# Reordering of the mask-resize and band-matrix prologue across the tensor and vector engines, with a new assignment of the two small PSUM banks and a reordered tail on the vector and pool engines

A Trainium2 kernel in raw Bass, reviewed for correctness before it was run.

## The reference

~~~python
import numpy as np
import jax
import jax.numpy as jnp
def _softmax(x, axis=-1):
    return jax.nn.softmax(x, axis=axis)
def _gelu(x):
    return jax.nn.gelu(x, approximate=True)
def _silu(x):
    return jax.nn.silu(x)
def _sigmoid(x):
    return jax.nn.sigmoid(x)
def _layernorm(x, axis=-1, eps=1e-05):
    m = jnp.mean(x, axis=axis, keepdims=True)
    v = jnp.var(x, axis=axis, keepdims=True)
    return (x - m) / jnp.sqrt(v + eps)
def _scatter_add(tgt, idx, src, axis=0):
    return tgt.at[idx].add(src)
def _segment_sum(src, seg, n):
    return jax.ops.segment_sum(src, seg, n)
kernel_name = 'mk_conv_preact_d2_conv_nchw256_r4_c5e8cd'
def setup_inputs(seed: int=0):
    np.random.seed(seed)
    _w = jnp.asarray
    def _rec_inputs():
        import jax
        import jax.numpy as jnp
        _gk = jax.random.key(seed)
        x = -0.0002023 + 1 * jax.random.normal(jax.random.fold_in(_gk, 1), (32, 64, 28, 28), jnp.float32)
        return x
    x = _rec_inputs()
    def _L0_conv_setup():
        import jax, jax.numpy as jnp
        import numpy as np
        PARALLEL = 4
        EPS = 1e-05
        @jax.custom_vjp
        def binarize(x):
            return jnp.sign(x)
        def _bin_fwd(x):
            return (jnp.sign(x), x)
        def _bin_bwd(x, g):
            return (g * (jnp.abs(x) <= 1.0).astype(g.dtype),)
        binarize.defvjp(_bin_fwd, _bin_bwd)
        def bconv3x3(x, w, groups, stride=1):
            return jax.lax.conv_general_dilated(binarize(x), binarize(w), window_strides=(stride, stride), padding=[(1, 1), (1, 1)], feature_group_count=groups, dimension_numbers=('NCHW', 'OIHW', 'NCHW'))
        def batchnorm(x, scale, bias, mean, var):
            inv = scale * jax.lax.rsqrt(var + EPS)
            return x * inv[None, :, None, None] + (bias - mean * inv)[None, :, None, None]
        key = jax.random.key(seed)
        ks = jax.random.split(key, 12)
        f32 = jnp.float32
        return {'x': jax.random.normal(ks[0], (32, 64, 28, 28), dtype=f32), 'w1': jax.random.normal(ks[1], (256, 64, 3, 3), dtype=f32), 'bn1_scale': jax.random.uniform(ks[2], (256,), dtype=f32), 'bn1_bias': jax.random.normal(ks[3], (256,), dtype=f32), 'bn1_mean': jax.random.normal(ks[4], (256,), dtype=f32), 'bn1_var': jax.random.uniform(ks[5], (256,), dtype=f32), 'w2': jax.random.normal(ks[6], (256, 64, 3, 3), dtype=f32), 'bn2_scale': jax.random.uniform(ks[7], (256,), dtype=f32), 'bn2_bias': jax.random.normal(ks[8], (256,), dtype=f32), 'bn2_mean': jax.random.normal(ks[9], (256,), dtype=f32), 'bn2_var': jax.random.uniform(ks[10], (256,), dtype=f32), 'lambdas': jax.random.uniform(ks[11], (4,), dtype=f32)}
    _L0_conv_all = _L0_conv_setup()
    _L0_conv_in = {k: v for k, v in _L0_conv_all.items() if k in ('w1', 'bn1_scale', 'bn1_bias', 'bn1_mean', 'bn1_var', 'w2', 'bn2_scale', 'bn2_bias', 'bn2_mean', 'bn2_var', 'lambdas')}
    del _L0_conv_all
    def _L1_conv_setup():
        import jax, jax.numpy as jnp
        import numpy as np
        SELECTED_CLASSES = 5
        EPS = 1e-05
        key = jax.random.key(seed)
        k1, k2, k3 = jax.random.split(key, 3)
        x = jax.random.normal(k1, (8, 64, 32, 32), dtype=jnp.float32)
        masks = jax.random.uniform(k2, (8, 128, 128), dtype=jnp.float32)
        conv_w = jax.random.normal(k3, (1, 3, 7, 7), dtype=jnp.float32) * 0.05
        in_gamma = jnp.ones((64,), dtype=jnp.float32)
        in_beta = jnp.zeros((64,), dtype=jnp.float32)
        return {'x': x, 'masks': masks, 'conv_w': conv_w, 'in_gamma': in_gamma, 'in_beta': in_beta}
    _L1_conv_all = _L1_conv_setup()
    _L1_conv_in = {k: v for k, v in _L1_conv_all.items() if k in ('masks', 'conv_w', 'in_gamma', 'in_beta')}
    del _L1_conv_all
    return {'x': x, 'L0_conv_w1': _L0_conv_in['w1'], 'L0_conv_bn1_scale': _L0_conv_in['bn1_scale'], 'L0_conv_bn1_bias': _L0_conv_in['bn1_bias'], 'L0_conv_bn1_mean': _L0_conv_in['bn1_mean'], 'L0_conv_bn1_var': _L0_conv_in['bn1_var'], 'L0_conv_w2': _L0_conv_in['w2'], 'L0_conv_bn2_scale': _L0_conv_in['bn2_scale'], 'L0_conv_bn2_bias': _L0_conv_in['bn2_bias'], 'L0_conv_bn2_mean': _L0_conv_in['bn2_mean'], 'L0_conv_bn2_var': _L0_conv_in['bn2_var'], 'L0_conv_lambdas': _L0_conv_in['lambdas'], 'L1_conv_masks': _L1_conv_in['masks'], 'L1_conv_conv_w': _L1_conv_in['conv_w'], 'L1_conv_in_gamma': _L1_conv_in['in_gamma'], 'L1_conv_in_beta': _L1_conv_in['in_beta']}
def reference(x, L0_conv_w1, L0_conv_bn1_scale, L0_conv_bn1_bias, L0_conv_bn1_mean, L0_conv_bn1_var, L0_conv_w2, L0_conv_bn2_scale, L0_conv_bn2_bias, L0_conv_bn2_mean, L0_conv_bn2_var, L0_conv_lambdas, L1_conv_masks, L1_conv_conv_w, L1_conv_in_gamma, L1_conv_in_beta):
    import jax
    import jax.numpy as jnp
    def _L0_conv_ref(x, w1, bn1_scale, bn1_bias, bn1_mean, bn1_var, w2, bn2_scale, bn2_bias, bn2_mean, bn2_var, lambdas):
        import jax, jax.numpy as jnp
        import numpy as np
        PARALLEL = 4
        EPS = 1e-05
        @jax.custom_vjp
        def binarize(x):
            return jnp.sign(x)
        def _bin_fwd(x):
            return (jnp.sign(x), x)
        def _bin_bwd(x, g):
            return (g * (jnp.abs(x) <= 1.0).astype(g.dtype),)
        binarize.defvjp(_bin_fwd, _bin_bwd)
        def bconv3x3(x, w, groups, stride=1):
            return jax.lax.conv_general_dilated(binarize(x), binarize(w), window_strides=(stride, stride), padding=[(1, 1), (1, 1)], feature_group_count=groups, dimension_numbers=('NCHW', 'OIHW', 'NCHW'))
        def batchnorm(x, scale, bias, mean, var):
            inv = scale * jax.lax.rsqrt(var + EPS)
            return x * inv[None, :, None, None] + (bias - mean * inv)[None, :, None, None]
        identity = x
        xr = jnp.tile(x, (1, PARALLEL, 1, 1))
        out = bconv3x3(xr, w1, groups=PARALLEL, stride=1)
        out = jax.nn.relu(batchnorm(out, bn1_scale, bn1_bias, bn1_mean, bn1_var))
        out = bconv3x3(out, w2, groups=PARALLEL, stride=1)
        out = batchnorm(out, bn2_scale, bn2_bias, bn2_mean, bn2_var)
        B, C, H, W = out.shape
        planes = C // PARALLEL
        out = out * jnp.repeat(lambdas, planes)[None, :, None, None]
        out = out.reshape(B, PARALLEL, planes, H, W).sum(axis=1)
        return jax.nn.relu(out + identity)
    def _L1_conv_ref(x, masks, conv_w, in_gamma, in_beta):
        import jax, jax.numpy as jnp
        import numpy as np
        SELECTED_CLASSES = 5
        EPS = 1e-05
        B, C, H, W = x.shape
        m = masks[:, None, :, :] if masks.ndim == 3 else masks
        m = jax.image.resize(m, (B, 1, H, H), method='bilinear')
        mid = x * m
        avg_out = jnp.mean(mid, axis=1, keepdims=True)
        max_out = jnp.max(mid, axis=1, keepdims=True)
        atten = jnp.concatenate([avg_out, max_out, m], axis=1)
        atten = jax.lax.conv_general_dilated(atten, conv_w, window_strides=(1, 1), padding=[(3, 3), (3, 3)], dimension_numbers=('NCHW', 'OIHW', 'NCHW'))
        atten = jax.nn.sigmoid(atten)
        out = mid * atten
        mu = jnp.mean(out, axis=(2, 3), keepdims=True)
        var = jnp.var(out, axis=(2, 3), keepdims=True)
        rn = (out - mu) * jax.lax.rsqrt(var + EPS)
        rn = rn * in_gamma[None, :, None, None] + in_beta[None, :, None, None]
        return jax.nn.relu(SELECTED_CLASSES * rn)
    def _gn(v, G=32, eps=1e-05):
        B_, C_, H_, W_ = v.shape
        g = v.reshape(B_, G, C_ // G, H_, W_)
        m = jnp.mean(g, axis=(2, 3, 4), keepdims=True)
        s = jnp.var(g, axis=(2, 3, 4), keepdims=True)
        return ((g - m) / jnp.sqrt(s + eps)).reshape(v.shape)
    def _ln_c(v, eps=1e-06):
        m = jnp.mean(v, axis=1, keepdims=True)
        s = jnp.var(v, axis=1, keepdims=True)
        return (v - m) / jnp.sqrt(s + eps)
    def _ln_t(v, eps=1e-05):
        m = jnp.mean(v, axis=-1, keepdims=True)
        s = jnp.var(v, axis=-1, keepdims=True)
        return (v - m) / jnp.sqrt(s + eps)
    def _to_tokens(v):
        B_, C_, H_, W_ = v.shape
        return v.reshape(B_, C_, H_ * W_).transpose(0, 2, 1)
    def _from_tokens(t, like):
        B_, C_, H_, W_ = like.shape
        return t.transpose(0, 2, 1).reshape(B_, C_, H_, W_)
    x = x + _L0_conv_ref(_gn(x), L0_conv_w1, L0_conv_bn1_scale, L0_conv_bn1_bias, L0_conv_bn1_mean, L0_conv_bn1_var, L0_conv_w2, L0_conv_bn2_scale, L0_conv_bn2_bias, L0_conv_bn2_mean, L0_conv_bn2_var, L0_conv_lambdas)
    x = x + _L1_conv_ref(_gn(x), L1_conv_masks, L1_conv_conv_w, L1_conv_in_gamma, L1_conv_in_beta)
    return x
_drawn_inputs = setup_inputs
def setup_inputs(seed=0):
    import zlib
    import numpy as np
    out = dict(_drawn_inputs(seed))
    spreads = {'L1_conv_in_gamma': (1.0, 0.2), 'L1_conv_in_beta': (0.0, 0.627)}
    factors = {'L1_conv_masks': 3.774}
    for name, (base, spread) in spreads.items():
        noise = np.random.default_rng([zlib.crc32(name.encode()), seed]).standard_normal(out[name].shape)
        drawn = base * np.exp(spread * noise) if base else spread * noise
        out[name] = jnp.asarray(drawn.astype(out[name].dtype))
    for name, factor in factors.items():
        out[name] = (out[name] * factor).astype(out[name].dtype)
    return out
~~~

## The kernel before

This version passed the check below.

Parts that the change does not touch are left out, as marked.

~~~python
from contextlib import ExitStack
import numpy as np
import concourse.bass as bass
from concourse import mybir
ALU = mybir.AluOpType
ACT = mybir.ActivationFunctionType
AX_X = mybir.AxisListType.X
F32 = mybir.dt.float32
BF16 = mybir.dt.bfloat16
F16 = mybir.dt.float16
P = 128
B, C, H, W = 32, 64, 28, 28
HW = H * W
HALF = HW // 2
RH = H // 2
NT = B // 2
G = 4
PW = W + 2
PAD = (H + 2) * PW
PADX = PAD + 32
KS = 5
CH = 4
CP = CH * W
NJ = H // CH
MB, MH, MW = 8, 128, 128
KW = 7
NCH = 3
EPS = 1e-5
ROUND = 1.5 * 2.0 ** 23
SHIFT = 2.0 ** 11
IMG = 2046.0
REACH = 600.0
SELECTED = 5.0
K_PAIR = 0
K_JOIN = K_PAIR + P
K_ROUND = K_JOIN + P
K_EPS = K_ROUND + 2
K_FIRST = K_EPS + 1
K_ID = K_FIRST
K_MEAN = K_ID + P
K_FOLD = K_MEAN + 2
K_SEL = K_FOLD + P
K_RH = K_SEL + 64
K_RW = K_RH + H
K_SCALE = K_RW + CH * CP
K_N = K_SCALE + 1
Q_SCALE, Q_BIAS, Q_MEAN, Q_VAR, Q_LAM, Q_GAMMA, Q_BETA, Q_N = 0, 4, 8, 12, 16, 18, 19, 20
LAST_SKEW = 7
STEPS = NT + LAST_SKEW
CLEARED = 5
CHAIN3 = 9
FIRST_LOOP = 10
# ... lines 53 to 65 left out
UNITS = ["c2_0", "c1_0", "c2_1", "join", "c1_1", "y"]
SKEW = {"join": 0, "c1": 1, "c2": 2, "y": 3}
# ... lines 68 to 80 left out
def build(nc, x, w1, w2, par, scale1, masks, att_w, cst, sel, out):
    x_v = x.rearrange("(t i) c h w -> t (i c) (h w)", i=2)
    out_v = out.rearrange("(t i) c h w -> t (i c) (h w)", i=2)
    m_dram = nc.dram_tensor("mask_rows", (B, HW), F32, kind="Internal").ap()
    a_dram = nc.dram_tensor("attention_rows", (B, HW), F32, kind="Internal").ap()
    m_group = m_dram.rearrange("(g b) (j n) -> g j b n", b=4, n=CP)
    a_group = a_dram.rearrange("(g b) (j n) -> g j b n", b=4, n=CP)
    ctx = ExitStack()
    with ctx:
        def sb(name, shape, dt):
            return ctx.enter_context(nc.sbuf_tensor(name, shape, dt))
        def sem(name):
            return ctx.enter_context(nc.semaphore(name))
        X = sb("X", [P, NT, HW], F32)
# ... lines 95 to 97 left out
        E = sb("E", [P, PADX], F16)
        R = sb("R", [P, 2, 2, PAD], F16)
# ... lines 100 to 104 left out
        RD = sb("RD", [P, 2, 2, 2, HW], F16)
# ... lines 106 to 108 left out
        att_b = sb("att_b", [P, 2, HW], F32)
        red = sb("red", [CP, NCH, NJ + 2, 4], F32)
        att_s = sb("att_s", [4 * NJ, CP], F32)
        bnst = sb("bnst", [P, 3, 2, 6], F32)
        mv1 = sb("mv1", [P, 2, 2], F32)
# ... lines 114 to 131 left out
        wa = sb("wa", [P, 2, 3, 64], BF16)
        cs = sb("cs", [P, K_N], F32)
        atw = sb("atw", [CH * KW, NCH * 3 * CH], F32)
        band = sb("band", [CP, NCH * 3 * CH, W], F32)
        prm = sb("prm", [P, Q_N], F32)
        pv = sb("pv", [P, 4], F32)
# ... lines 138 to 151 left out
        mhalf = sb("mhalf", [P, 4], F32)
        mh = sb("mh", [MW, MB, H], F32)
        mhw = sb("mhw", [CP, MB + 2, NJ], F32)
        mlo = sb("mlo", [CP, MB, NJ], F32)
        mT = sb("mT", [CP, B, NJ], F32)
        mR = sb("mR", [CP, 2, CP], F32)
        def late(t, n, rows=P):
            return o[0:rows, :, :].rearrange("p t n -> p (t n)")[:, t * HW:t * HW + n]
        w1f = late(4, KS * 2 * P)
        w2f = late(6, 2 * 9 * 64)
        mfull = late(8, MB * MW, MH).rearrange("p (b w) -> p b w", w=MW)
        selz = late(10, W * CP, CH * KW).rearrange("p (w n) -> p w n", n=CP)
        scale_f = late(15, 2 * P)
        w1s = ctx.enter_context(nc.sbuf_tensor("w1s", [P, KS, 2 * P], F16))
        scale_s = ctx.enter_context(nc.sbuf_tensor("scale_s", [P, 2 * P], F16))
        w2s = ctx.enter_context(nc.sbuf_tensor("w2s", [P, 2, 9, 64], BF16))
        big = [ctx.enter_context(nc.psum_tensor(f"big{i}", [P, 2, 512], F32)) for i in range(3)]
        small = [ctx.enter_context(nc.psum_tensor(f"small{i}", [P, 512], F32)) for i in range(2)]
        x_in = [sem(f"x_in{i}") for i in range(2)]
        w1_in, w2_in, par_in, cst_in, mask_in, att_in = (
            sem(n) for n in ("w1_in", "w2_in", "par_in", "cst_in", "mask_in", "att_in"))
        cst_rest = sem("cst_rest")
        w1_signs, w1_ready, join_ready = sem("w1_signs"), sem("w1_ready"), sem("join_ready")
        w2_signs, w2_ready, scale_in = sem("w2_signs"), sem("w2_ready"), sem("scale_in")
        cleared, prep, prep_pow, bn1_ready = sem("cleared"), sem("prep"), sem("prep_pow"), sem("bn1_ready")
        mix_ready, beta_ready, beta_sum = sem("mix_ready"), sem("beta_ready"), sem("beta_sum")
        mask_h, mask_hs, mask_hw, mask_mix, mask_turned, mask_rows = (
            sem(n) for n in ("mask_h", "mask_hs", "mask_hw", "mask_mix", "mask_turned", "mask_rows"))
        mask_stored, band_made, band_ready, half_ready = (
            sem(n) for n in ("mask_stored", "band_made", "band_ready", "half_ready"))
        stats1, stats2, stats3 = sem("stats1"), sem("stats2"), sem("stats3")
        local1, local2 = sem("local1"), sem("local2")
# ... lines 184 to 225 left out
        def _(sp):
# ... lines 227 to 281 left out
            for g in range(2):
                sp.wait_ge(mask_rows, g + 1)
                sp.dma_start(m_dram.rearrange("(g b) (j n) -> g (b j) n", g=2, n=CP)[g], mR[:, g, :])\
                  .then_inc(mask_stored, 16)
            sp.wait_ge(mask_stored, 32)
# ... lines 287 to 307 left out
        def _(pool):
# ... lines 309 to 322 left out
            def power1(a):
                if a.runs():
                    pool.wait_ge(var1, a.t + 1)
                    pool.tensor_tensor(r1[:, bass.ds(a.t, 1)], ve1[:, a.par:a.par + 1], mhalf[:, 0:1],
                                       ALU.pow).then_inc(rstd1, 1)
            def power2(a):
                if not a.runs():
                    return
# ... lines 331 to 335 left out
                waits_apart(pool, a, (rstd2, a.t + 1), (turned, a.t * 3 - 3))
                pool.tensor_scalar(diag[:, a.par, :], cs[:, K_ID:K_ID + P + 2], r2p[:, a.par:a.par + 1], 1.0,
                                   ALU.mult, ALU.mult).then_inc(diag_ready, 1)
                pool.tensor_copy(r2[:, bass.ds(a.t, 1)], r2p[:, a.par:a.par + 1]).then_inc(rstd2_kept, 1)
            def mask_column(a):
                if not a.runs():
                    return
                wait(pool, mask_mix, 8)
                wait(pool, att_done, a.half)
                pool.tensor_copy(red[:, 2, 1:NJ + 1, 2 * a.par:2 * a.par + 2].rearrange("p j b -> p b j"),
                                 mT[:, bass.ds(a.t * 2, 2), :])\
                    .then_inc(mask_col, 1)
            def add_x(a):
# ... lines 349 to 351 left out
            def scale3(a):
# ... lines 353 to 357 left out
                chain = [(tmp3[:, 1:2], tmp3[:, 0:1], tmp3[:, 0:1], ALU.mult),
                         (tmp3[:, 2:3], tmp3[:, 0:1], g5[:, 0:1], ALU.mult),
                         (tmp3[:, 3:4], mv3[:, a.par, 1:2], tmp3[:, 1:2], ALU.mult),
                         (tmp3[:, 4:5], tmp3[:, 3:4], cs[:, K_EPS:K_EPS + 1], ALU.add),
                         (tmp3[:, 5:6], tmp3[:, 4:5], mhalf[:, 0:1], ALU.pow),
                         (sc, tmp3[:, 5:6], tmp3[:, 2:3], ALU.mult),
# ... lines 364 to 367 left out
                    if n == 2:
                        pool.wait_ge(stats3, a.t * 3 + 3)
                    pool.tensor_tensor(dst, one, two, op).then_inc(steps3, 1)
            def step(h, j):
                add_x(Pair(h, j - 4))
                scale3(Pair(h, j - 7))
                power1(Pair(h, j))
                power2(Pair(h, j - 4))
                mask_column(Pair(h, j - 4))
                last_sum(pool, Pair(h, j - 7))
                attend(pool, Pair(h, j - 6))
            step(0, 0)
            clear_borders()
            pool.wait_ge(cst_rest, 16)
            pool.wait_ge(cleared, CLEARED)
            for k in range(1, FIRST_LOOP):
                step(k // 2, k % 2)
            with pool.Fori(FIRST_LOOP // 2, NT // 2) as h:
                step(h, 0)
                step(h, 1)
            step(NT // 2, 0)
            add_x(Pair(0, 13))
            add_x(Pair(0, 14))
            power2(Pair(0, 13))
            mask_column(Pair(0, 13))
            scale3(Pair(0, 10))
            last_sum(pool, Pair(0, 10))
            power2(Pair(0, 14))
            attend(pool, Pair(0, 11))
            mask_column(Pair(0, 14))
            scale3(Pair(0, 11))
            last_sum(pool, Pair(0, 11))
            power2(Pair(0, 15))
            mask_column(Pair(0, 15))
            attend(pool, Pair(0, 12))
            attend(pool, Pair(0, 13))
            scale3(Pair(0, 12))
            scale3(Pair(0, 13))
            last_sum(pool, Pair(0, 12))
            last_sum(pool, Pair(0, 13))
            scale3(Pair(0, 14))
            scale3(Pair(0, 15))
        @block.scalar
        def _(act):
            act.dma_start(prm[:, :], par).then_inc(par_in, 16)
            act.dma_start(cs[:, 0:K_FIRST], cst[:, 0:K_FIRST]).then_inc(cst_in, 16)
            act.dma_start(scale_f, scale1.partition_broadcast(P)).then_inc(scale_in, 16)
            act.dma_start(cs[:, K_FIRST:K_N], cst[:, K_FIRST:K_N]).then_inc(cst_rest, 16)
            act.dma_start(mfull, masks.rearrange("b h w -> h b w")).then_inc(mask_in, 16)
            act.dma_start(selz, sel).then_inc(att_in, 16)
            act.dma_start(atw[:, :], att_w).then_inc(att_in, 16)
            def sign_x(a):
                if not a.runs():
                    return
                act.wait_ge(mean1, a.t + 1)
                wait(act, joined, a.t)
                act.activation(signs[:, :], X[:, a.t, :], ACT.Sign, bias=nm1[:, a.par:a.par + 1]).then_inc(signed, 1)
            def pack_signs(a):
                if not a.runs():
                    return
                wait(act, cleared, 1)
                act.wait_ge(joined, a.t + 1)
                b = Pair(a.h, a.off - 1)
                if b.runs():
                    act.wait_ge(spread[b.par], (b.half + 1) * 32)
                for i in range(2):
                    first_at = PW + 1 + i * RH * PW
                    act.activation(E[:, first_at:first_at + RH * PW].rearrange("p (h w) -> p h w", w=PW)[:, :, 0:W],
                                   big[unit_slot("join")][:, i, 0:HALF].rearrange("p (h w) -> p h w", w=W),
                                   ACT.Copy).then_inc(packed, 1)
            def round_sums1(a, q):
# ... lines 439 to 442 left out
                act.activation(round1[:, :].rearrange("p (a n) -> p a n", a=2),
                               big[unit_slot(f"c1_{q}")][:, :, 0:HALF], ACT.Identity,
                               bias=cs[:, K_ROUND:K_ROUND + 1], scale=1.0 / IMG).then_inc(rounded1, 1)
                act.wait_ge(rounded1, a.t * 2 + q + 1)
                wait(act, gated, a.t * 4 + 2 * q - 2)
                act.activation(first[:, q, :], round1[:, :], ACT.Identity, bias=cs[:, K_ROUND + 1:K_ROUND + 2])\
                   .then_inc(whole1, 1)
            def round_sums2(a, i):
# ... lines 451 to 454 left out
                act.activation(round2[:, :].rearrange("p (a n) -> p a n", a=2),
                               big[unit_slot(f"c2_{i}")][:, :, 0:HALF], ACT.Identity,
                               bias=cs[:, K_ROUND:K_ROUND + 1]).then_inc(rounded2, 1)
                act.wait_ge(rounded2, a.t * 2 + i + 1)
                wait(act, y_done, a.t - 1)
                act.activation(RD[:, a.par, i, 0, :], round2[:, :], ACT.Identity,
                               bias=cs[:, K_ROUND + 1:K_ROUND + 2]).then_inc(whole2, 1)
            def start_sum(a):
                if not a.runs():
# ... lines 464 to 476 left out
            def sigmoid(a):
# ... lines 478 to 480 left out
                wait(act, att_stored, a.half * 16)
                act.activation(att_s[:, :], small[1][0:4 * NJ, 0:CP], ACT.Sigmoid).then_inc(sigm, 1)
            def last_relu(a):
                if not a.runs():
# ... lines 485 to 525 left out
        def _(dve):
# ... lines 527 to 531 left out
            def stats_x(a):
# ... lines 533 to 536 left out
                stats_of(a, 0, X[:, a.t, :], stats1, local1, mv1)
            def group_terms(a, n, mv, nm, ps, group, mean, chain, ve, var):
                dve.wait_ge(group, a.t + 1)
                dve.tensor_scalar(nm, ps[:, 0:1], -1.0, None, ALU.mult).then_inc(mean, 1)
                dve.tensor_scalar(tmp[:, n:n + 1], ps[:, 1:2], EPS, None, ALU.add).then_inc(chain, 1)
                dve.wait_ge(mean, a.t + 1)
                dve.tensor_tensor(dm[:, n:n + 1], mv[:, a.par, 0:1], nm, ALU.add).then_inc(chain, 1)
# ... lines 544 to 546 left out
            def terms1(a):
# ... lines 548 to 552 left out
                wait(dve, var1, a.t)
                group_terms(a, 0, mv1, nm1[:, a.par:a.par + 1], small[1], group1, mean1, steps1, ve1, var1)
            def make_bias1(a):
                if not a.runs():
# ... lines 557 to 587 left out
            def finish_block(a):
# ... lines 589 to 594 left out
                dve.tensor_tensor(both, y, both, ALU.add).then_inc(y_added, 1)
            def finish_last(a):
                finish_block(a)
                dve.wait_ge(y_added, a.t + 1)
                dve.wait_ge(x1_ready, a.t)
                dve.scalar_tensor_tensor(X[:, a.t, :], acc0[:, a.par, :], 0.0, X[:, a.t, :], ALU.max, ALU.add)\
                   .then_inc(x1_ready, 1)
            def stats_x1(a):
                if not a.runs():
                    return
                waits_apart(dve, a, (x1_ready, a.t + 1), (local2, a.t), (group2, a.t - 1), (var2, a.t - 1))
                stats_of(a, 1, X[:, a.t, :], stats2, local2, mv2)
            def terms2(a):
                if not a.runs():
                    return
                wait(dve, var2, a.t)
                wait(dve, rstd2, a.t - 1)
                group_terms(a, 1, mv2, nm2[:, bass.ds(a.t, 1)], small[0], group2, mean2, steps2, ve2, var2)
            def make_u(a):
                if not a.runs():
                    return
# ... lines 616 to 618 left out
                dve.scalar_tensor_tensor(u[:, a.par, :], X[:, a.t, :], nm2[:, bass.ds(a.t, 1)],
                                         mask_b[:, a.par, :], ALU.add, ALU.mult).then_inc(u_ready, 1)
            def reduce_chunks(a, n):
                if not a.runs():
                    return
                dve.wait_ge(turned, a.t * 3 + n + 1)
                wait(dve, att_done, a.half)
                j0, nj = 3 * n, min(3, NJ - 3 * n)
                ps = small[n % 2][0:CP, 0:nj * (P + 2)].rearrange("p (j m) -> p j m", m=P + 2)
                dst = [red[:, c, 1 + j0:1 + j0 + nj, 2 * a.par:2 * a.par + 2] for c in range(2)]
                dve.tensor_reduce(dst[1], ps[:, :, 0:P].rearrange("p j (i c) -> p j i c", i=2), AX_X, ALU.max)\
                   .then_inc(maxed, 1)
                dve.tensor_copy(dst[0], ps[:, :, P:P + 2]).then_inc(pooled, 1)
            def stats_o(a):
                if not a.runs():
                    return
# ... lines 635 to 639 left out
            def step(h, j):
                reduce_chunks(Pair(h, j - 5), 1)
                reduce_chunks(Pair(h, j - 5), 2)
                stats_x(Pair(h, j))
                stats_o(Pair(h, j - 7))
                terms1(Pair(h, j))
                stats_x1(Pair(h, j - 4))
                split_sums(Pair(h, j - 2), 0)
                make_bias1(Pair(h, j - 1))
                gates(Pair(h, j - 1), 0)
                terms2(Pair(h, j - 4))
                make_u(Pair(h, j - 4))
                split_sums(Pair(h, j - 2), 1)
                reduce_chunks(Pair(h, j - 4), 0)
                gates(Pair(h, j - 1), 1)
                finish_block(Pair(h, j - 3))
# ... lines 656 to 678 left out
            def sign_weights():
                dve.wait_ge(cst_in, 16)
                dve.tensor_copy(join_w[:, :], cs[:, K_JOIN:K_JOIN + P]).then_inc(join_ready, 1)
                dve.wait_ge(w1_signs, 2)
                for s in range(KS):
# ... lines 684 to 686 left out
                link(dve.tensor_tensor(kap[:, :], shf[:, 2:4], prm[:, Q_LAM:Q_LAM + 2], ALU.mult))
                dve.tensor_tensor(kaps[:, :], kap[:, 0:1], kap[:, 1:2], ALU.add).then_inc(beta_sum, 1)
                link(dve.tensor_tensor(alpha[:, 0:1], inv[:, 3:4], prm[:, Q_LAM + 1:Q_LAM + 2], ALU.mult))
                link(dve.tensor_scalar(alpha[:, 1:2], inv[:, 2:3], prm[:, Q_LAM:Q_LAM + 1], -SHIFT,
                                       ALU.mult, ALU.mult))
                link(dve.tensor_copy(part[:, 0, :], alpha[:, :]))
                link(dve.tensor_tensor(rest[:, 0, :], alpha[:, :], part[:, 0, :], ALU.subtract))
                link(dve.tensor_copy(part[:, 1, :], rest[:, 0, :]))
                link(dve.tensor_tensor(rest[:, 1, :], rest[:, 0, :], part[:, 1, :], ALU.subtract))
                link(dve.tensor_copy(part[:, 2, :], rest[:, 1, :]))
                link(dve.tensor_scalar(g5[:, :], prm[:, Q_GAMMA:Q_GAMMA + 2], SELECTED, None, ALU.mult))
            def mix_weights():
                for kind in range(2):
                    for n in range(3):
                        dve.tensor_scalar(wa[:, kind, n, :], cs[:, K_SEL:K_SEL + 64],
                                          part[:, n, kind:kind + 1], None, ALU.mult).then_inc(mix_ready, 1)
            def keep_beta():
                dve.wait_ge(beta_sum, 2)
                dve.tensor_copy(beta[:, :], small[0][:, 0:1]).then_inc(beta_ready, 1)
            def scale_w2():
                dve.wait_ge(w2_signs, 1)
                dve.tensor_scalar(w2t[:, :, :, :].rearrange("p q t o -> p (q t o)"),
                                  w2s[:, :, :, :].rearrange("p q t o -> p (q t o)"),
                                  cs[:, K_SCALE:K_SCALE + 1], None, ALU.mult).then_inc(w2_ready, 1)
            def keep_mask_h():
                dve.wait_ge(mask_h, 1)
                dve.tensor_copy(mh[:, :, :].rearrange("p b h -> p (b h)"), small[0][:, 0:MB * H])\
                   .then_inc(mask_hs, 1)
            def mask_work():
                dve.wait_ge(mask_hw, 1)
                ps = small[1][0:CP, 0:MB * NJ].rearrange("p (b j) -> p b j", j=NJ)
                dve.tensor_copy(mhw[:, 1:MB + 1, :], ps).then_inc(mask_hs, 1)
                dve.tensor_copy(mhw[:, 0, :], ps[:, 0, :]).then_inc(mask_hs, 1)
                dve.tensor_copy(mhw[:, MB + 1, :], ps[:, MB - 1, :]).then_inc(mask_hs, 1)
                dve.wait_ge(mask_hs, 4)
                n_r = B // MB
                m_v = mT[:, :, :].rearrange("p (b r) j -> p b r j", r=n_r)
                for r in range(n_r):
                    at = (r + 0.5) / n_r - 0.5
                    lo = 0 if at < 0 else 1
                    hi_w = at + 1 if at < 0 else at
                    dve.tensor_scalar(mlo[:, :, :], mhw[:, lo:lo + MB, :], 1.0 - hi_w, None, ALU.mult)\
                       .then_inc(mask_mix, 1)
                    dve.wait_ge(mask_mix, 2 * r + 1)
                    dve.scalar_tensor_tensor(m_v[:, :, r, :], mhw[:, lo + 1:lo + 1 + MB, :], hi_w, mlo[:, :, :],
                                             ALU.mult, ALU.add).then_inc(mask_mix, 1)
                    dve.wait_ge(mask_mix, 2 * r + 2)
            def keep_mask_rows():
                for g in range(2):
                    dve.wait_ge(mask_turned, g + 1)
                    dve.tensor_copy(mR[:, g, :], small[g][0:CP, 0:CP]).then_inc(mask_rows, 1)
            def keep_band(i):
                dve.wait_ge(band_made, i + 1)
                n = NCH * 3 * CH
                dve.tensor_copy(band[:, :, RH * i:RH * (i + 1)],
                                small[i][0:CP, 0:RH * n].rearrange("p (w c) -> p c w", c=n)).then_inc(band_ready, 1)
            dve.wait_ge(par_in, 16)
            dve.tensor_scalar(pv[:, :], prm[:, Q_VAR:Q_VAR + 4], EPS, None, ALU.add).then_inc(prep, 1)
            n_prep[0] += 1
            stats_x(Pair(0, 0))
            terms1(Pair(0, 0))
            sign_weights()
            stats_x(Pair(0, 1))
            terms1(Pair(0, 1))
            scales()
            thresholds()
            mix_scales()
            keep_mask_h()
            scale_w2()
            dve.wait_ge(cst_rest, 16)
            mix_weights()
            dve.wait_ge(cleared, CLEARED)
            gates(Pair(0, 0), 0)
            keep_beta()
            make_bias1(Pair(0, 0))
            mask_work()
            gates(Pair(0, 0), 1)
            keep_band(0)
            stats_x(Pair(0, 2))
            keep_mask_rows()
            terms1(Pair(0, 2))
            split_sums(Pair(0, 0), 0)
            make_bias1(Pair(0, 1))
            gates(Pair(0, 1), 0)
            split_sums(Pair(0, 0), 1)
            gates(Pair(0, 1), 1)
            keep_band(1)
            for k in range(3, FIRST_LOOP):
                step(k // 2, k % 2)
            with dve.Fori(FIRST_LOOP // 2, NT // 2) as h:
                step(h, 0)
                step(h, 1)
            step(NT // 2, 0)
            for stage, t, *unit in (
                    (reduce_chunks, 12, 1), (reduce_chunks, 12, 2), (stats_o, 10), (finish_block, 14), (stats_x1, 13),
                    (terms2, 13), (make_u, 13), (split_sums, 15, 0), (stats_x1, 14), (reduce_chunks, 13, 0),
                    (reduce_chunks, 13, 1), (reduce_chunks, 13, 2), (split_sums, 15, 1), (terms2, 14), (make_u, 14),
                    (finish_last, 15), (stats_o, 11), (reduce_chunks, 14, 0), (reduce_chunks, 14, 1),
                    (reduce_chunks, 14, 2), (stats_x1, 15), (terms2, 15), (make_u, 15), (reduce_chunks, 15, 0),
                    (reduce_chunks, 15, 1), (reduce_chunks, 15, 2), (stats_o, 12), (stats_o, 13)):
                stage(Pair(0, t), *unit)
            for t in (14, 15):
                attend(dve, Pair(0, t))
                stats_o(Pair(0, t))
            dve.wait_ge(fin_added, 14)
            for t in (14, 15):
                last_sum(dve, Pair(0, t))
        @block.tensor
        def _(pe):
            def group_stats(a, mv, local, ps, group):
                pe.wait_ge(local, a.t + 1)
                pe.matmul(ps[:, 0:2], cs[:, K_PAIR:K_PAIR + P], mv[:, a.par, :], start=True, stop=True)\
                  .then_inc(group, 1)
            def after_sigmoid(a):
                off = a.step - 5
                b = Pair(a.h, off if off % 2 else off - 1)
                if b.runs():
                    pe.wait_ge(sigm, b.half + 1)
            def stats_x(a):
                if not a.runs():
                    return
                b = Pair(a.h, a.off - 5)
                if b.runs():
                    pe.wait_ge(pooled, b.t * 3 + 2)
                wait(pe, var1, a.t)
                group_stats(a, mv1, local1, small[1], group1)
            def stats_x1(a):
                if not a.runs():
                    return
                b = Pair(a.h, a.off - 1)
                if b.runs():
                    pe.wait_ge(pooled, b.t * 3 + 3)
                group_stats(a, mv2, local2, small[0], group2)
            def free_big(name, h, j, freed=None):
                if freed:
# ... lines 822 to 837 left out
            def join(h, j):
# ... lines 839 to 845 left out
                for hh in range(2):
                    mm = pe.matmul(big[unit_slot("join")][:, hh, 0:HALF], join_w[:, :],
                                   signs[:, HALF * hh:HALF * (hh + 1)], start=True, stop=True)
                mm.then_inc(joined, 1)
            def window(row0, dy, dx, src):
                at = (row0 + dy) * PW + dx
                return bass.AP(src.tensor, src.offset + at, [list(src.ap[0]), [PW, RH], [1, W]])
            def conv1(h, j, q):
                a = Pair(h, j - SKEW["c1"])
# ... lines 855 to 860 left out
                for hh in range(2):
                    for s, (copy, dy, dx) in enumerate(taps):
                        mm = pe.matmul(acc[:, hh, 0:HALF], w1t[:, s, q * P:(q + 1) * P],
                                       window(RH * hh, dy, dx, R[:, a.par, copy, :]),
                                       start=(s == 0), stop=(s == KS - 1))
                mm.then_inc(conv1_done, 1)
            def conv2(h, j, i, between=lambda: None, freed=None):
                a = Pair(h, j - SKEW["c2"])
# ... lines 869 to 874 left out
                for hh in range(2):
                    if hh == 1:
                        between()
                    for t in range(9):
                        for q in range(2):
                            mm = pe.matmul(acc[64 * q:64 * q + 64, hh, 0:HALF], w2t[:, q, t, :],
                                           window(RH * hh, t // 3, t % 3, S2[:, a.par, i, q, :]),
                                           start=(t == 0), stop=(t == 8))
                mm.then_inc(conv2_done, 1)
            def mix(h, j, freed=None):
                a = Pair(h, j - SKEW["y"])
# ... lines 886 to 890 left out
                for hh in range(2):
                    for m in range(6):
                        for i in range(2):
                            mm = pe.matmul(acc[64 * i:64 * i + 64, hh, 0:HALF], wa[:, m // 3, m % 3, :],
                                           RD[:, a.par, i, m // 3, HALF * hh:HALF * (hh + 1)],
                                           start=(m == 0), stop=(m == 5))
                mm.then_inc(y_done, 1)
            def turn(a, n):
                if not a.runs():
# ... lines 900 to 909 left out
                else:
                    pe.wait_ge(pooled, a.t * 3 + 1)
                for j in range(3 * n, min(3 * n + 3, NJ)):
                    at = (j - 3 * n) * (P + 2)
                    mm = pe.matmul(small[n % 2][0:CP, at:at + P + 2], u[:, a.par, CP * j:CP * (j + 1)],
                                   diag[:, a.par, :], start=True, stop=True)
                mm.then_inc(turned, 1)
            def attention(a):
                if a.par == 0 or not a.runs():
# ... lines 919 to 924 left out
                for m in range(9):
                    c, dj = m // 3, m % 3
                    mm = pe.matmul(small[1][0:4 * NJ, 0:CP], red[:, c, dj:dj + NJ, :].rearrange("p j b -> p (j b)"),
                                   band[:, m * CH:(m + 1) * CH, :].rearrange("p k w -> p (k w)"),
                                   start=(m == 0), stop=(m == 8))
                mm.then_inc(att_done, 1)
            def step(h, j):
                def at(skew):
                    a = Pair(h, j - skew)
                    a.h, a.off, a.step = h, j - skew, j
                    return a
                conv2(h, j, 0)
                stats_x(at(0))
                conv1(h, j, 0)
                attention(at(5))
                conv2(h, j, 1, lambda: stats_x1(at(4)))
                join(h, j)
                conv1(h, j, 1)
                turn(at(4), 0)
                turn(at(4), 1)
                mix(h, j)
                turn(at(4), 2)
            def resize_mask():
                pe.wait_ge(mask_in, 16)
                for b in range(MB):
                    mm = pe.matmul(small[0][:, b * H:(b + 1) * H], mfull[:, b, :], cs[:, K_RH:K_RH + H],
                                   start=True, stop=True)
                mm.then_inc(mask_h, 1)
            def resize_mask_w():
                pe.wait_ge(mask_hs, 1)
                for k in range(CH):
                    mm = pe.matmul(small[1][0:CP, 0:MB * NJ], cs[:, K_RW + CP * k:K_RW + CP * (k + 1)],
                                   mh[:, :, k:H:CH], start=(k == 0), stop=(k == CH - 1))
                mm.then_inc(mask_hw, 1)
            def band_matrices(i):
                pe.wait_ge(att_in, 32)
                n = NCH * 3 * CH
                for w in range(RH):
                    mm = pe.matmul(small[i][0:CP, w * n:(w + 1) * n], selz[:, RH * i + w, :], atw[:, :],
                                   start=True, stop=True)
                mm.then_inc(band_made, 1)
            def turn_mask():
                pe.wait_ge(mask_mix, 8)
                for g in range(2):
                    pe.matmul(small[g][0:CP, 0:CP], mT[:, 16 * g:16 * g + 16, :].rearrange("p b j -> p (b j)"),
                              cs[0:CP, K_ID:K_ID + CP], start=True, stop=True).then_inc(mask_turned, 1)
            def pair(t, skew):
                a = Pair(0, t)
                a.step = t + skew
                return a
            pe.wait_ge(cst_in, 16)
            stats_x(pair(0, 0))
            join(0, 0)
            stats_x(pair(1, 0))
            pe.wait_ge(cst_rest, 16)
            resize_mask()
            pe.wait_ge(w1_ready, KS)
            conv1(0, 1, 0)
            join(0, 1)
            pe.wait_ge(mask_hs, 1)
            pe.wait_ge(beta_sum, 1)
            pe.matmul(small[0][:, 0:1], cs[:, K_FOLD:K_FOLD + P], kaps[:, :], start=True, stop=True)\
              .then_inc(beta_sum, 1)
            pe.wait_ge(var1, 2)
            resize_mask_w()
            conv1(0, 1, 1)
            pe.wait_ge(beta_ready, 1)
            band_matrices(0)
            pe.wait_ge(w2_ready, 1)
            conv2(0, 2, 0)
            pe.wait_ge(band_ready, 1)
            turn_mask()
            pe.wait_ge(mask_rows, 2)
            stats_x(pair(2, 0))
            conv1(0, 2, 0)
            conv2(0, 2, 1)
            join(0, 2)
            conv1(0, 2, 1)
            pe.wait_ge(var1, 3)
            band_matrices(1)
            pe.wait_ge(band_ready, 2)
            pe.wait_ge(mix_ready, 6)
            for k in range(3, FIRST_LOOP):
                step(k // 2, k % 2)
            with pe.Fori(FIRST_LOOP // 2, NT // 2) as h:
                step(h, 0)
                step(h, 1)
            step(NT // 2, 0)
            mix(0, 17, freed=(y_added, 14))
            conv2(0, 17, 0)
            stats_x1(pair(13, 4))
            conv2(0, 17, 1, freed=(y_added, 15))
            for n in range(3):
                turn(pair(13, 4), n)
            stats_x1(pair(14, 4))
            attention(pair(13, 5))
            mix(0, 18)
            for n in range(3):
                turn(pair(14, 4), n)
            stats_x1(pair(15, 4))
            for n in range(3):
                turn(pair(15, 4), n)
            attention(pair(15, 5))
def resize_weights(n_in, n_out):
    f = np.float32
    inv = f(1.0) / f(n_out / n_in)
    kernel = max(inv, f(1.0))
    at = (np.arange(n_out, dtype=f) + f(0.5)) * inv - f(0.5)
    w = np.maximum(f(0), f(1) - np.abs(at[None, :] - np.arange(n_in, dtype=f)[:, None]) / kernel)
    return (w / w.sum(axis=0, keepdims=True)).astype(f)
def constants():
    cst = np.zeros((P, K_N), np.float32)
    cst[:, K_ID:K_ID + P] = np.eye(P)
    ch = np.arange(P)
    for i in range(2):
# ... lines 1040 to 1044 left out
    for k in range(CH):
        cst[:, K_RW + CP * k + W * k:K_RW + CP * k + W * (k + 1)] = resize_weights(MW, W)
    cst[:, K_JOIN:K_JOIN + P] = cst[:, K_FOLD:K_FOLD + P] * np.where(ch < 64, IMG, 1.0)[:, None]
    cst[:, K_ROUND], cst[:, K_ROUND + 1], cst[:, K_EPS] = ROUND, -ROUND, EPS
    cst[:, K_SCALE] = np.where(ch < 64, 1.0 / SHIFT, 1.0)
    sel = np.zeros((CH, KW, W, CH, W), np.float32)
    for k in range(CH):
        for dx in range(KW):
            sel[k, dx, :, k, :] = np.eye(W, k=dx - 3)
    return cst, sel.reshape(CH * KW, W, CP)
def kernel(x, L0_conv_w1, L0_conv_bn1_scale, L0_conv_bn1_bias, L0_conv_bn1_mean, L0_conv_bn1_var, L0_conv_w2,
           L0_conv_bn2_scale, L0_conv_bn2_bias, L0_conv_bn2_mean, L0_conv_bn2_var, L0_conv_lambdas,
# ... lines 1057 to 1073 left out
    prm[:, Q_GAMMA] = np.tile(np.asarray(L1_conv_in_gamma), 2)
    prm[:, Q_BETA] = np.tile(np.asarray(L1_conv_in_beta), 2)
# ... lines 1076 to 1089 left out
    args = {n: nc.dram_tensor(f"in_{n}", a.shape, mybir.dt.from_np(a.dtype), kind="ExternalInput").ap()
            for n, a in arrays.items()}
    out = nc.dram_tensor("out", (B, C, H, W), F32, kind="ExternalOutput").ap()
# ... lines 1093 to 1096 left out
~~~

## The change

The change takes mask resizing off the start-up critical path: the first convolutions and the beta sum run first, and the mask steps fill later gaps. The two small PSUM banks are reassigned so that the mask chain lives mostly in `small[0]`, while the first band half and the turned mask use `small[1]`, with one semaphore increment for both turned halves. In the tail, the last pair's group statistics, `power2(15)` and `mask_column(15)` move ahead of the third-stage statistics and scale of pair 11, so that the last attention starts sooner.

~~~diff
--- before.py
+++ after.py
@@ -394,12 +394,12 @@
             last_sum(pool, Pair(0, 10))
             power2(Pair(0, 14))
             attend(pool, Pair(0, 11))
             mask_column(Pair(0, 14))
+            power2(Pair(0, 15))
+            mask_column(Pair(0, 15))
             scale3(Pair(0, 11))
             last_sum(pool, Pair(0, 11))
-            power2(Pair(0, 15))
-            mask_column(Pair(0, 15))
             attend(pool, Pair(0, 12))
             attend(pool, Pair(0, 13))
             scale3(Pair(0, 12))
             scale3(Pair(0, 13))
@@ -713,9 +713,9 @@
                 dve.tensor_copy(mh[:, :, :].rearrange("p b h -> p (b h)"), small[0][:, 0:MB * H])\
                    .then_inc(mask_hs, 1)
             def mask_work():
                 dve.wait_ge(mask_hw, 1)
-                ps = small[1][0:CP, 0:MB * NJ].rearrange("p (b j) -> p b j", j=NJ)
+                ps = small[0][0:CP, 0:MB * NJ].rearrange("p (b j) -> p b j", j=NJ)
                 dve.tensor_copy(mhw[:, 1:MB + 1, :], ps).then_inc(mask_hs, 1)
                 dve.tensor_copy(mhw[:, 0, :], ps[:, 0, :]).then_inc(mask_hs, 1)
                 dve.tensor_copy(mhw[:, MB + 1, :], ps[:, MB - 1, :]).then_inc(mask_hs, 1)
                 dve.wait_ge(mask_hs, 4)
@@ -731,16 +731,16 @@
                     dve.scalar_tensor_tensor(m_v[:, :, r, :], mhw[:, lo + 1:lo + 1 + MB, :], hi_w, mlo[:, :, :],
                                              ALU.mult, ALU.add).then_inc(mask_mix, 1)
                     dve.wait_ge(mask_mix, 2 * r + 2)
             def keep_mask_rows():
+                dve.wait_ge(mask_turned, 1)
                 for g in range(2):
-                    dve.wait_ge(mask_turned, g + 1)
-                    dve.tensor_copy(mR[:, g, :], small[g][0:CP, 0:CP]).then_inc(mask_rows, 1)
+                    dve.tensor_copy(mR[:, g, :], small[1][0:CP, CP * g:CP * (g + 1)]).then_inc(mask_rows, 1)
             def keep_band(i):
                 dve.wait_ge(band_made, i + 1)
                 n = NCH * 3 * CH
                 dve.tensor_copy(band[:, :, RH * i:RH * (i + 1)],
-                                small[i][0:CP, 0:RH * n].rearrange("p (w c) -> p c w", c=n)).then_inc(band_ready, 1)
+                                small[1 - i][0:CP, 0:RH * n].rearrange("p (w c) -> p c w", c=n)).then_inc(band_ready, 1)
             dve.wait_ge(par_in, 16)
             dve.tensor_scalar(pv[:, :], prm[:, Q_VAR:Q_VAR + 4], EPS, None, ALU.add).then_inc(prep, 1)
             n_prep[0] += 1
             stats_x(Pair(0, 0))
@@ -750,27 +750,27 @@
             terms1(Pair(0, 1))
             scales()
             thresholds()
             mix_scales()
-            keep_mask_h()
             scale_w2()
             dve.wait_ge(cst_rest, 16)
             mix_weights()
             dve.wait_ge(cleared, CLEARED)
             gates(Pair(0, 0), 0)
             keep_beta()
+            keep_band(0)
             make_bias1(Pair(0, 0))
-            mask_work()
             gates(Pair(0, 0), 1)
-            keep_band(0)
+            keep_mask_h()
             stats_x(Pair(0, 2))
-            keep_mask_rows()
             terms1(Pair(0, 2))
             split_sums(Pair(0, 0), 0)
             make_bias1(Pair(0, 1))
             gates(Pair(0, 1), 0)
             split_sums(Pair(0, 0), 1)
+            mask_work()
             gates(Pair(0, 1), 1)
+            keep_mask_rows()
             keep_band(1)
             for k in range(3, FIRST_LOOP):
                 step(k // 2, k % 2)
             with dve.Fori(FIRST_LOOP // 2, NT // 2) as h:
@@ -780,10 +780,10 @@
             for stage, t, *unit in (
                     (reduce_chunks, 12, 1), (reduce_chunks, 12, 2), (stats_o, 10), (finish_block, 14), (stats_x1, 13),
                     (terms2, 13), (make_u, 13), (split_sums, 15, 0), (stats_x1, 14), (reduce_chunks, 13, 0),
                     (reduce_chunks, 13, 1), (reduce_chunks, 13, 2), (split_sums, 15, 1), (terms2, 14), (make_u, 14),
-                    (finish_last, 15), (stats_o, 11), (reduce_chunks, 14, 0), (reduce_chunks, 14, 1),
-                    (reduce_chunks, 14, 2), (stats_x1, 15), (terms2, 15), (make_u, 15), (reduce_chunks, 15, 0),
+                    (finish_last, 15), (reduce_chunks, 14, 0), (stats_x1, 15), (reduce_chunks, 14, 1),
+                    (reduce_chunks, 14, 2), (terms2, 15), (make_u, 15), (stats_o, 11), (reduce_chunks, 15, 0),
                     (reduce_chunks, 15, 1), (reduce_chunks, 15, 2), (stats_o, 12), (stats_o, 13)):
                 stage(Pair(0, t), *unit)
             for t in (14, 15):
                 attend(dve, Pair(0, t))
@@ -952,57 +952,60 @@
                 mm.then_inc(mask_h, 1)
             def resize_mask_w():
                 pe.wait_ge(mask_hs, 1)
                 for k in range(CH):
-                    mm = pe.matmul(small[1][0:CP, 0:MB * NJ], cs[:, K_RW + CP * k:K_RW + CP * (k + 1)],
+                    mm = pe.matmul(small[0][0:CP, 0:MB * NJ], cs[:, K_RW + CP * k:K_RW + CP * (k + 1)],
                                    mh[:, :, k:H:CH], start=(k == 0), stop=(k == CH - 1))
                 mm.then_inc(mask_hw, 1)
             def band_matrices(i):
                 pe.wait_ge(att_in, 32)
                 n = NCH * 3 * CH
                 for w in range(RH):
-                    mm = pe.matmul(small[i][0:CP, w * n:(w + 1) * n], selz[:, RH * i + w, :], atw[:, :],
+                    mm = pe.matmul(small[1 - i][0:CP, w * n:(w + 1) * n], selz[:, RH * i + w, :], atw[:, :],
                                    start=True, stop=True)
                 mm.then_inc(band_made, 1)
             def turn_mask():
                 pe.wait_ge(mask_mix, 8)
                 for g in range(2):
-                    pe.matmul(small[g][0:CP, 0:CP], mT[:, 16 * g:16 * g + 16, :].rearrange("p b j -> p (b j)"),
-                              cs[0:CP, K_ID:K_ID + CP], start=True, stop=True).then_inc(mask_turned, 1)
+                    mm = pe.matmul(small[1][0:CP, CP * g:CP * (g + 1)],
+                                   mT[:, 16 * g:16 * g + 16, :].rearrange("p b j -> p (b j)"),
+                                   cs[0:CP, K_ID:K_ID + CP], start=True, stop=True)
+                mm.then_inc(mask_turned, 1)
             def pair(t, skew):
                 a = Pair(0, t)
                 a.step = t + skew
                 return a
             pe.wait_ge(cst_in, 16)
             stats_x(pair(0, 0))
             join(0, 0)
             stats_x(pair(1, 0))
-            pe.wait_ge(cst_rest, 16)
-            resize_mask()
             pe.wait_ge(w1_ready, KS)
             conv1(0, 1, 0)
             join(0, 1)
-            pe.wait_ge(mask_hs, 1)
+            pe.wait_ge(cst_rest, 16)
             pe.wait_ge(beta_sum, 1)
             pe.matmul(small[0][:, 0:1], cs[:, K_FOLD:K_FOLD + P], kaps[:, :], start=True, stop=True)\
               .then_inc(beta_sum, 1)
             pe.wait_ge(var1, 2)
-            resize_mask_w()
+            band_matrices(0)
             conv1(0, 1, 1)
             pe.wait_ge(beta_ready, 1)
-            band_matrices(0)
+            resize_mask()
             pe.wait_ge(w2_ready, 1)
             conv2(0, 2, 0)
             pe.wait_ge(band_ready, 1)
-            turn_mask()
-            pe.wait_ge(mask_rows, 2)
             stats_x(pair(2, 0))
             conv1(0, 2, 0)
+            pe.wait_ge(mask_hs, 1)
+            resize_mask_w()
             conv2(0, 2, 1)
             join(0, 2)
             conv1(0, 2, 1)
             pe.wait_ge(var1, 3)
+            pe.wait_ge(mask_hs, 4)
+            turn_mask()
             band_matrices(1)
+            pe.wait_ge(mask_rows, 2)
             pe.wait_ge(band_ready, 2)
             pe.wait_ge(mix_ready, 6)
             for k in range(3, FIRST_LOOP):
                 step(k // 2, k % 2)
~~~

## The check

The check is the build for the chip, then a run in the instruction-level simulator with its race detector on. The run must end, and the outputs must be finite and agree with the reference within bounds. The ways it can end:

A. it passes
B. a data race: two accesses to the same memory (SBUF, PSUM or DRAM) that nothing orders, a PSUM bank conflict among them
C. a semaphore race: a wait that different increments can meet, or an increment or clear that is not ordered with a wait and can change what the wait sees
D. deadlock or hang: instructions wait on each other for ever, whether the build finds the cycle, the simulator stops, or the run times out
E. NaN or inf turns up in an output or on the way
F. wrong values: finite, but they differ from the reference by more than the check allows
G. a read of memory that was never written or still holds another tile's data, or an access out of bounds
H. the build refuses the kernel: no space, an operand or instruction that the hardware rules do not allow, or a check of the builder such as low-precision accumulation
I. the chip stops the program with an error

## The review, before the run

**`small[0]`, in the new order.** Each reuse is ordered.
- The beta matmul comes first. `keep_beta` reads it, and `pe.wait_ge(beta_ready, 1)` precedes `resize_mask`.
- `keep_mask_h` reads that result and raises `mask_hs` to 1. PE waits for 1 before `resize_mask_w`.
- Three copies in `mask_work` raise `mask_hs` to 4. PE waits for 4 before `band_matrices(1)`, which fills columns 0..503.
- `keep_band(1)` raises `band_ready` to 2, which PE waits for before step 3.

**`small[1]`.** Also ordered.
- `pe.wait_ge(var1, 2)` precedes `band_matrices(0)`, and `band_ready` 1 precedes `stats_x(pair(2, 0))`.
- `var1` 3 precedes `turn_mask`, and `mask_rows` 2 precedes the loop.
- `turn_mask` writes columns 0..223. Its single increment sits on the second matmul and PE completes in order, so one `mask_turned` wait covers both halves. Each half is a single start/stop matmul, so clearing the written bits loses nothing.

**Bank indices.** `1 - i` appears in both `band_matrices` and `keep_band`. `resize_mask_w` and `mask_work` both use `small[0]`.

**Prologue deadlock.** Apart from the band steps and PE's `cst_rest` wait, the non-mask DVE and PE sequences keep their relative order.
- `keep_mask_h` needs `resize_mask`, which precedes `conv2(0, 2, 0)`.
- `mask_work` needs `resize_mask_w`, which needs only `mask_hs` 1.
- SP now gets `mask_rows` after `conv1(0, 2, 0)`. That is safe if pair 1's spread is issued before SP's mask wait. The lines are hidden, but any other order would already have been slow.

**Tail.**
- `stats_x1(15)` still has its waits on `x1_ready`, `local2`, `group2` and `var2`.
- PE's `stats_x1(pair(15, 4))` needs `pooled` 45, which comes from `reduce_chunks(14, 2)`. That stays before `terms2(15)`.
- Pool's `power2(15)` needs `terms2(15)`, which no longer sits behind `stats_o(11)`.
- `make_u(14)` already preceded `stats_o(11)`, and pool's `attend(12)` follows `scale3(11)`. So `make_u` cannot have been waiting for the attend two pairs earlier.
- The residual risk is ACT running `last_relu(11)` before the sigmoid of pair 13, in hidden lines.

**The constants `cs`.** This place deserves the least trust. The table arrives in two DMAs, and `cs[:, K_FIRST:K_N]` signals `cst_rest`. `K_SCALE` is the last column (`K_N = K_SCALE + 1`), so it belongs to the second DMA.

`scale_w2` reads `cs[:, K_SCALE:K_SCALE + 1]` after waiting only for `w2_signs`. DVE's own `dve.wait_ge(cst_rest, 16)` stands after `scale_w2()`.

Before the change, `keep_mask_h()` ran just ahead of `scale_w2()`. It waited for `mask_h`, which PE raises in `resize_mask()`, behind `pe.wait_ge(cst_rest, 16)`. That indirect chain ordered the read. The change moves `keep_mask_h` past `gates(Pair(0, 0), 1)`, so the chain is gone.

Possible substitutes:
- `cst_in` covers only columns below `K_FIRST`.
- `group1` 2 comes from `stats_x(pair(1, 0))`, and PE now waits for `cst_rest` only after `join(0, 1)`.
- Pool waits for `cst_rest` after `step(0, 0)` and `clear_borders()`. The bn `prep_pow` work appears to precede that.
- `w2_signs` comes from ACT. ACT issues the DMA, but issuing does not mean landing: the Trainium skill (DMA: Bandwidth & Descriptors) says only the full completion count shows the data has landed. The visible ACT reads of `cs` use `K_ROUND`, in the first part.
- ACT's w2 signs cannot hang on `round_sums1(0, 1)`, which waits for `gated` 2. DVE raises that after `scale_w2`.

So a DMA write and a DVE read of column `K_SCALE` have no visible order. The transfer is 799 floats on 128 partitions, about 409 KB, and probably lands first. The values would then be right, and a detector that follows semaphore order would still report the pair. A late landing would be a read of unwritten memory.

**Numerics.** The arithmetic is unchanged.

Chances: A 0.13, B 0.74, C 0.01, D 0.06, E 0.01, F 0.01, G 0.03, H 0.005, I 0.005.

Forecast: B

## The result

The version failed with a data race.

~~~text
RaceCondition: Single-core race (core 0)
READ(cs) without proper synchronization with prior op WRITE(cs) that updates cst_rest to 16, but this READ only waited on cst_rest >= 0. The prior op is SDMA packets on HWDGE queue of Activation (qActDynamicHW) engines 0,1,2,3,4,5,6,7,8,9,10,11,12,13,14,15 (#3 on engine 0).
Prior Instruction I-1054 : ACT DMACopy out=[dt.float32@cs_set+259:[[1058, 128], [1, 799]]] in=[dt.float32@in_cst_set+259:[[1058, 128], [1, 799]]] queue=qActDynamicHW mode=Copy oob_is_err=True cce_op=AluOpType.bypass single_packet=False ant_dge_precooked=True  update:S[cst_rest]+=16
Current Instruction I-1768 : DVE TensorScalarPtr wait:S[w2_signs]>=1 out=[dt.bfloat16@w2t_set:[[1152, 128], [1, 1152]]] in=[dt.bfloat16@w2s_set:[[1152, 128], [1, 1152]], dt.float32@cs_set+1057:[[1058, 128], [1, 1]]] op0=AluOpType.mult reverse0=False op1=AluOpType.bypass reverse1=False apply_transpose=False is_tensor_scalar_addr=False is_scalar_tensor_tensor=False is_tensor_tensor_scan=False negate_second_output=False  update:S[w2_ready]++1
~~~

## The repair

A later version passed the same check. Against the failing version:

~~~diff
--- before.py
+++ after.py
@@ -745,20 +745,20 @@
             n_prep[0] += 1
             stats_x(Pair(0, 0))
             terms1(Pair(0, 0))
             sign_weights()
             stats_x(Pair(0, 1))
             terms1(Pair(0, 1))
             scales()
             thresholds()
             mix_scales()
+            dve.wait_ge(cst_rest, 16)
             scale_w2()
-            dve.wait_ge(cst_rest, 16)
             mix_weights()
             dve.wait_ge(cleared, CLEARED)
             gates(Pair(0, 0), 0)
             keep_beta()
             keep_band(0)
             make_bias1(Pair(0, 0))
             gates(Pair(0, 0), 1)
             keep_mask_h()
             stats_x(Pair(0, 2))
~~~

## Why

The fault is the place of one wait on the vector engine. `scale_w2` reads a scalar column, `cs[:, K_SCALE:K_SCALE + 1]`, after waiting only for `w2_signs`. DVE's own `dve.wait_ge(cst_rest, 16)` stood after the call.

The column numbers match the tool's message.
- `K_FIRST` is 128 + 128 + 2 + 1 = 259.
- `K_RW` is 609, so `K_SCALE` is 609 + 4 · 112 = 1057, and `K_N` is 1058.
- The second load, `act.dma_start(cs[:, K_FIRST:K_N], cst[:, K_FIRST:K_N])`, writes columns 259 to 1057, which is 799 columns. The message shows `cs_set+259` with a count of 799.
- The reading instruction takes `cs_set+1057`, the last column of that load. It writes `w2t_set` and updates `w2_ready`, so it is the `tensor_scalar` in `scale_w2`.
- Its only printed wait is `S[w2_signs]>=1`. The tool adds that the read "only waited on cst_rest >= 0".

The missing order had existed indirectly before the change:
1. PE ran `pe.wait_ge(cst_rest, 16)`, then `resize_mask()`, whose last matmul raised `mask_h`.
2. DVE ran `keep_mask_h()`, which starts with `dve.wait_ge(mask_h, 1)`.
3. DVE ran `scale_w2()` directly after it.

So the late DVE wait did no harm while `keep_mask_h()` stood in front. That version passed.

The change moved `keep_mask_h()` to after `gates(Pair(0, 0), 1)`. On PE it moved the `cst_rest` wait to after `join(0, 1)` and `resize_mask()` to after the wait for `beta_ready`. What the visible code has DVE wait for before `scale_w2()` no longer includes anything that follows a wait for `cst_rest`. In particular, PE's first two `stats_x` calls, which raise `group1`, come before PE's wait. The message confirms that no other path, in lines left out or elsewhere, carried the order.

The repair swaps two lines, so `dve.wait_ge(cst_rest, 16)` precedes `scale_w2()`. This cures the fault: the read cannot start until the full count has arrived, and by then the data has landed. The wait adds no cycle of waits, because ACT issues that load at the start of its stream, ahead of any of its waits. `mix_weights()`, which reads `K_SEL` from the same load, still follows the wait.

The repair touches nothing else. The bank swap in `band_matrices`, `keep_band`, `resize_mask_w`, `mask_work` and `turn_mask`, the single `mask_turned` increment, the delayed mask chain and both reordered tails stay as they were, and the later version passed. Apart from the moves of `keep_mask_h()`, `resize_mask()` and PE's `cst_rest` wait, which took the old order away, none of them plays a part in this failure.

The message stops at the first pair. It does not show whether the load had in fact landed when the read was executed. Restoring `keep_mask_h()`, `resize_mask()` and PE's `cst_rest` wait to their old places would also restore the old order of this read, at the cost of what the reordering set out to do; that variant was not run against the new bank assignment.

## On a chip

Harm is possible but depends on timing: if the load landed after the read, `w2t` would be built from whatever bytes the column held before, and the results could be wrong without any error. The Trainium skill page "DMA: Bandwidth & Descriptors" states that only the full completion count shows that all data has landed. No run on a chip is shown, and since the load is about 409 KB and is issued early, it would probably be in place by then.

## The review in hindsight

The forecast was right, and the named place was the one the tool reported. The deciding step was to ask which DMA each column of `cs` belongs to ("`K_SCALE` is the last column (`K_N = K_SCALE + 1`), so it belongs to the second DMA") and then to see what had ordered that read before the change. Finding that `keep_mask_h()` had carried the order through PE's wait turned an unremarkable move of one call into a removed dependency.

The search for substitute orderings was also needed: it went through `cst_in`, `group1`, pool's wait and `w2_signs`. Two of its links were softer than the rest. "The bn `prep_pow` work appears to precede that" rests on lines that are left out. The `w2_signs` step says that `round_sums1(0, 1)` waits for `gated` 2, but the visible wait, `wait(act, gated, a.t * 4 + 2 * q - 2)`, works out to 0 there. The tool's `cst_rest >= 0` settles both.

The concerns left open, about SP's mask wait and about `last_relu(11)` in the tail, did not show up. Those parts are unchanged in the version that passed.

## What to carry to other kernels

When a call that contains a wait is moved, list every later instruction on that engine that the wait was covering, including reads it ordered only through another engine's wait. When one SBUF table arrives in several DMAs, map each column range to its semaphore and check each reader against the one that covers its columns. Put the direct wait in front of the first reader on each engine: a wait that stands after a reader does not protect that reader, and the gap can go unnoticed while an indirect chain holds.
